# A change to a kernel

A Trainium2 kernel in raw Bass. Each change is traced through the code before it is run; then its result is given, and at the end why.

## The inputs

From the reference program:

~~~python
kernel_name = 'mk_metaformer_d1_conv_nhwc128_d1a0ff'
_drawn_inputs = setup_inputs
def setup_inputs(seed: int = 0):
    np.random.seed(seed)
    _w = jnp.asarray
    def _rec_inputs():
        import jax
        import jax.numpy as jnp
        _gk = jax.random.key(seed)
        x = -0.0002091 + 1 * jax.random.normal(jax.random.fold_in(_gk, 1), (16, 112, 112, 128), jnp.float32)
        return x
    x = _rec_inputs()
    def _L0_conv_setup():
        import jax, jax.numpy as jnp
        import numpy as np
        WS = 7
        NH = 8
        C = 128
        HS = C // NH
        def _rel_index(ws):
            coords = np.stack(np.meshgrid(np.arange(ws), np.arange(ws), indexing='ij'), 0).reshape(2, -1)
            rel = coords[:, :, None] - coords[:, None, :] + (ws - 1)
            return jnp.asarray(rel[0] * (2 * ws - 1) + rel[1])
        key = jax.random.key(seed)
        ks = jax.random.split(key, 6)
        B, H, W = (16, 112, 112)
        s = 0.02
        return {'x': jax.random.normal(ks[0], (B, H, W, C), jnp.float32), 'w_q': jax.random.normal(ks[1], (C, C), jnp.float32) * s, 'w_k': jax.random.normal(ks[2], (C, C), jnp.float32) * s, 'w_v': jax.random.normal(ks[3], (C, C), jnp.float32) * s, 'w_o': jax.random.normal(ks[4], (C, C), jnp.float32) * s, 'b_o': jnp.zeros((C,), jnp.float32), 'rel_bias': jax.random.normal(ks[5], ((2 * WS - 1) ** 2, NH), jnp.float32) * s}
    _L0_conv_all = _L0_conv_setup()
    _L0_conv_in = {k: v for k, v in _L0_conv_all.items() if k in ('w_q', 'w_k', 'w_v', 'w_o', 'b_o', 'rel_bias', )}
    del _L0_conv_all
    def _L0_ffn_setup():
        import jax, jax.numpy as jnp
        import numpy as np
        BN_EPS = 1e-05
        key = jax.random.key(seed)
        k1, k2, k3 = jax.random.split(key, 3)
        B, T, I, H = (64, 2048, 128, 128)
        x = jax.random.normal(k1, (B, T, I), dtype=jnp.float32)
        W = jax.random.normal(k2, (H, I), dtype=jnp.float32) * (1.0 / np.sqrt(I))
        V = jnp.linalg.qr(jax.random.normal(k3, (H, H), dtype=jnp.float32))[0]
        gamma = jnp.ones((H,), dtype=jnp.float32)
        beta = jnp.zeros((H,), dtype=jnp.float32)
        return {'x': x, 'W': W, 'V': V, 'gamma': gamma, 'beta': beta}
    _L0_ffn_all = _L0_ffn_setup()
    _L0_ffn_in = {k: v for k, v in _L0_ffn_all.items() if k in ('W', 'V', 'gamma', 'beta', )}
    del _L0_ffn_all
    return {
        "x": x,
        "L0_conv_w_q": _L0_conv_in["w_q"],
        "L0_conv_w_k": _L0_conv_in["w_k"],
        "L0_conv_w_v": _L0_conv_in["w_v"],
        "L0_conv_w_o": _L0_conv_in["w_o"],
        "L0_conv_b_o": _L0_conv_in["b_o"],
        "L0_conv_rel_bias": _L0_conv_in["rel_bias"],
        "L0_ffn_W": _L0_ffn_in["W"],
        "L0_ffn_V": _L0_ffn_in["V"],
        "L0_ffn_gamma": _L0_ffn_in["gamma"],
        "L0_ffn_beta": _L0_ffn_in["beta"],
    }
def setup_inputs(seed=0):
    import zlib
    import numpy as np
    out = dict(_drawn_inputs(seed))
    spreads = {'L0_conv_b_o': (0.0, 0.1), 'L0_ffn_gamma': (1.0, 0.556), 'L0_ffn_beta': (0.0, 0.414)}
    factors = {'L0_conv_w_q': 8.0,
     'L0_conv_w_k': 8.0,
     'L0_conv_w_v': 8.0,
     'L0_conv_w_o': 8.0,
     'L0_conv_rel_bias': 8.0}
    for name, (base, spread) in spreads.items():
        noise = np.random.default_rng([zlib.crc32(name.encode()), seed]).standard_normal(out[name].shape)
        drawn = base * np.exp(spread * noise) if base else spread * noise
        out[name] = jnp.asarray(drawn.astype(out[name].dtype))
    for name, factor in factors.items():
        out[name] = (out[name] * factor).astype(out[name].dtype)
    return out
~~~

## The kernel

This version passes the check below. Parts that the changes do not touch are left out, as marked.

~~~python
from contextlib import ExitStack
import concourse.bass as bass
from concourse import mybir
F32 = mybir.dt.float32
BF16 = mybir.dt.bfloat16
I32 = mybir.dt.int32
ALU = mybir.AluOpType
ACT = mybir.ActivationFunctionType
AX_X = mybir.AxisListType.X
C = 128
NH, HS = 8, 16
WS = 7
N = WS * WS
NW = 16
PW = WS * NW
ST = NW * N
HP = NH // 2
# ... lines 18 to 25 stand in the diff
HALF = ST // 2
CS = 4
NG = 4
WARM = 16
LN1_EPS, LN2_EPS, BN_EPS = 1e-6, 1e-5, 1e-5
# ... lines 31 to 40 stand in the diff
    if not (isinstance(value, int) and value <= 0):
        eng.wait_ge(semaphore, value)
def nth(half, par, ahead=0):
    return half + (par + ahead) // 2 + 1
def build(nc, images, x, w_q, w_k, w_v, w_o, b_o, rel_bias, ffn_w, ffn_wT, ffn_vT, gamma, beta, ident, x1_rec, out):
    NS = x.shape[0]
    with ExitStack() as ctx:
        def sb(name, shape, dt=F32):
            return ctx.enter_context(nc.sbuf_tensor(name, shape, dt))
        identity = sb("identity", [128, 128])
# ... lines 51 to 55 left out
def phase_a(nc, NS, x, w_q, w_k, w_v, w_o, b_o, rel_bias, ffn_wT, ident, x1_rec, identity, minus_half, acc1, acc2):
    with ExitStack() as ctx:
        def sb(name, shape, dt=F32):
            return ctx.enter_context(nc.sbuf_tensor(name, shape, dt))
        def sem(name):
            return ctx.enter_context(nc.semaphore(name))
        w_in = {k: sb(f"w{k}_in", [128, C]) for k in "qkvu"}
        center = sb("center", [128, 128])
        wq = sb("wq", [128, C])
        wk = sb("wk", [128, C])
        wv = sb("wv", [128, C])
        wu = sb("wu", [128, C])
# ... lines 68 to 82 stand in the diff
        eps = sb("eps", [PW, 2, WS])
        c32 = sb("c32", [PW, 2, WS])
        st = [sb(f"st{i}", [PW, 2, WS]) for i in range(5)]
        rs = sb("rs", [PW, 2, WS])
        xn = sb("xn", [PW, WS, C])
# ... lines 88 to 113 stand in the diff
        evac = {k: sem(f"{k}_evac") for k in ("xT", "k", "v", "q", "ot", "o", "x2T", "u")}
        s_psum = sem("s_psum")
        biased = sem("biased")
        max_ready = sem("max_ready")
        shifted = sem("shifted")
        t_psum = sem("t_psum")
        p_ready = sem("p_ready")
        av_psum = sem("av_psum")
        rden_ready = sem("rden_ready")
        on_ready = sem("on_ready")
        bn1_ready = sem("bn1_ready")
        bn2_ready = sem("bn2_ready")
        st_steps = sem("st_steps")
        rs_ready = sem("rs_ready")
        xn_ready = sem("xn_ready")
        acc1_done = sem("acc1_done")
        usq_ready = sem("usq_ready")
# ... lines 131 to 138 stand in the diff
                u -= 2
                if u < 0:
                    u += len(SHARED)
                    back = back - 1
                if isinstance(back, int) and back < -3:
# ... lines 144 to 150 stand in the diff
                body(s // 2, s % 2)
            with eng.Fori(2, NS // 2 - 2) as half:
                body(half, 0)
                body(half, 1)
            for s in range(NS - 4, NS + 3):
                body(s // 2, s % 2)
# ... lines 157 to 171 stand in the diff
                    at_least(sp, xn_ready, s + 2)
                    sp.dma_start(xs[1 - par][:, :, :], at_strip(x, s + 3)).then_inc(x_in[1 - par], 16)
                if exists(s - 1):
                    if exists(s - 3):
                        sp.wait_ge(rec_out[1 - par], 16 * nth(half, par, -3))
# ... lines 177 to 186 stand in the diff
            bodies(sp, body)
            for i in range(2):
                sp.wait_ge(rec_out[i], 16 * (NS // 2))
        @block.gpsimd
        def _(pool):
            nc.gpsimd.memset(bias_runs[:, :, :], 0.0).then_inc(setup, 1)
            nc.gpsimd.memset(minus_half[:, :, :], -0.5).then_inc(setup, 1)
# ... lines 194 to 204 stand in the diff
            def statistics(half, par):
                s = 2 * half + par
                if not (exists(s + 2) or exists(s - 2)):
                    return
                at_least(pool, evac["u"], 2 * (s - 2) if exists(s - 3) else 0)
                if exists(s + 2):
                    pool.wait_ge(bn1_ready, s + 3)
# ... lines 212 to 216 left out
                TT(st[0][:, :, :], halves[:, :, :, 0, 1], halves[:, :, :, 1, 1], ALU.subtract).then_inc(st_steps, 1)
                TT(st[1][:, :, :], halves[:, :, :, 0, 2], halves[:, :, :, 1, 2], ALU.add).then_inc(st_steps, 1)
                pool.wait_ge(st_steps, done + 1)
                TT(st[2][:, :, :], st[0][:, :, :], st[0][:, :, :], ALU.mult).then_inc(st_steps, 1)
                pool.wait_ge(st_steps, done + 2)
                TT(st[3][:, :, :], st[1][:, :, :], eps[:, :, :], ALU.add).then_inc(st_steps, 1)
                pool.wait_ge(st_steps, done + 3)
                TT(st[4][:, :, :], st[2][:, :, :], c32[:, :, :], ALU.mult).then_inc(st_steps, 1)
                pool.wait_ge(st_steps, done + 5)
                TT(st[3][:, :, :], st[3][:, :, :], st[4][:, :, :], ALU.add).then_inc(st_steps, 1)
                pool.wait_ge(st_steps, done + 6)
                TT(rs[:, :, :], st[3][:, :, :], minus_half[0:PW, :, :], ALU.pow).then_inc(rs_ready, 1)
            def body(half, par):
                s = 2 * half + par
                for d in range(DS):
                    if d == 0 and exists(s - 3):
                        pool.wait_ge(evac["u"], 2 * (s - 2))
                        at_least(pool, acc1_done, s - 3)
                        nc.gpsimd.tensor_tensor(acc1[:, :, :], acc1[:, :, :], rec[1 - par][:, :, C:REC],
                                                ALU.add).then_inc(acc1_done, 1)
                    if d == 1 and exists(s - 3):
                        pool.wait_ge(usq_ready, s - 2)
                        at_least(pool, acc2_done, s - 3)
                        nc.gpsimd.tensor_tensor(acc2[:, :, :], acc2[:, :, :], usq[:, :, :],
                                                ALU.add).then_inc(acc2_done, 1)
                    if d == 2:
                        statistics(half, par)
                    if d == 3 and exists(s + 2):
                        pool.wait_ge(rs_ready, s + 3)
                        at_least(pool, psum["xT"], 2 * (s + 2))
                        nc.gpsimd.tensor_tensor(xn[:, :, :], xs[par][:, :, :],
                                                rs[:, 0, :, None].to_broadcast([PW, WS, C]),
# ... lines 249 to 256 stand in the diff
        def _(pe):
            pe.wait_ge(consts, 16 * NCONST)
            pe.wait_ge(setup, NSETUP)
            pe.wait_ge(made, 2)
            for k, w in enumerate("qkvu"):
                nc.tensor.matmul(h_bank[k % 2][:, C * (k // 2):C * (k // 2) + C], center[:, :], w_in[w][:, :],
                                 start=True, stop=True).then_inc(centered, 1)
            pe.wait_ge(made, NMADE)
            def shared(s, par, use):
                what, part, rel, d, _ = SHARED[use]
                strip = s + rel
                if not exists(strip):
                    return
                dst = h_bank[use % 2]
                wait_bank(pe, s, use)
                lo, hi = TILES[part % 2]
                if what == "xT":
                    pe.wait_ge(xn_ready, strip + 1)
                    for t in range(lo, hi):
                        mm = nc.tensor.transpose(dst[:, (t - lo) * PW:(t - lo + 1) * PW], xn[:, t, :],
                                                 identity[0:PW, 0:PW])
                elif what in ("q", "k"):
                    if what == "k":
                        pe.wait_ge(evac["xT"], 2 * (strip + 1))
                    mm = nc.tensor.matmul(dst[:, 0:ST // 2], (wq if what == "q" else wk)[:, :],
                                          xT[:, part * NW // 2:(part + 1) * NW // 2, :], start=True, stop=True)
# ... lines 283 to 304 stand in the diff
                        mm = nc.tensor.transpose(dst[:, (t - lo) * PW:(t - lo + 1) * PW], rec[par][:, t, 0:C],
                                                 identity[0:PW, 0:PW])
                else:
                    pe.wait_ge(evac["x2T"], 2 * strip + part + 1)
                    for t in range(lo, hi):
                        mm = nc.tensor.matmul(dst[0:PW, (t - lo) * C:(t - lo + 1) * C], x2T[:, t * PW:(t + 1) * PW],
                                              wu[:, :], start=True, stop=True)
                mm.then_inc(psum[what], 1)
            def body(half, par):
                s = 2 * half + par
                for d in range(DS):
                    late = s if d >= 2 else s - 1
# ... lines 317 to 327 stand in the diff
                            shared(s, par, use)
                    if exists(s):
                        if d == 0:
# ... lines 331 to 363 stand in the diff
            bodies(pe, body)
        @block.scalar
        def _(act):
            def read_shared(half, par, use):
                s = 2 * half + par
                what, part, rel, d, _ = SHARED[use]
                strip = s + rel
# ... lines 371 to 377 stand in the diff
                    if part == 0:
                        at_least(act, psum["q"], 2 * strip)
                    ins = nc.scalar.activation(xT[:, :, lo * WS:hi * WS],
                                               src[:, 0:(hi - lo) * PW].rearrange("p (n w) -> p w n", w=NW), ACT.Copy)
                elif what == "k":
                    if part == 0:
                        at_least(act, s_psum, DS * (strip - 1))
                    ins = nc.scalar.activation(kT[1 - par][:, cols], src[:, 0:ST // 2], ACT.Copy)
                elif what == "q":
# ... lines 387 to 409 stand in the diff
                    ins = nc.scalar.activation(x2T[:, lo * PW:hi * PW], src[:, 0:(hi - lo) * PW], ACT.Copy)
                ins.then_inc(evac[what], 1)
            def body(half, par):
                s = 2 * half + par
                for d in range(DS):
                    late = s if d >= 2 else s - 1
                    b = DS * s + d - 2
# ... lines 417 to 428 stand in the diff
                        nc.scalar.activation(usq[:, :, :], rec[1 - par][:, :, C:REC], ACT.Square).then_inc(usq_ready, 1)
                    for use in range(len(SHARED)):
                        if SHARED[use][3:] == (d, 1):
                            read_shared(half, par, use)
            act.wait_ge(made, NMADE)
            bodies(act, body)
        @block.vector
        def _(dve):
# ... lines 437 to 473 stand in the diff
                if not exists(s + 3):
                    return
                if step == 0:
                    dve.wait_ge(x_in[1 - par], 16 * nth(half, par, 3))
                    at_least(dve, rs_ready, s + 2)
                lo, hi = TILES[step]
                for t in range(lo, hi):
                    ins = nc.vector.bn_stats(bn[1 - par][:, 0, t, :], xs[1 - par][:, t, :])
                if step == 1:
                    ins.then_inc(bn1_ready, 1)
            def ln2(s, par):
# ... lines 485 to 487 left out
                dve.wait_ge(evac["o"], 2 * (s - 1))
                for t in range(WS):
                    ins = nc.vector.bn_stats(bn[par][:, 1, t, :], rec[par][:, t, 0:C])
                ins.then_inc(bn2_ready, 1)
            def read_shared(half, par, use):
                s = 2 * half + par
                what, part, rel, d, _ = SHARED[use]
                strip = s + rel
                if what not in ("o", "u") or not exists(strip):
# ... lines 497 to 506 stand in the diff
                    if part == 0:
                        dve.wait_ge(rs_ready, s + 3)
                        at_least(dve, acc1_done, strip - 1)
                        at_least(dve, usq_ready, strip - 1)
                    nc.vector.tensor_tensor(rec[par][:, lo:hi, C:REC], src,
                                            rs[:, 1, lo:hi, None].to_broadcast([PW, hi - lo, C]),
                                            ALU.mult).then_inc(evac["u"], 1)
            def body(half, par):
                s = 2 * half + par
                for d in range(DS):
                    late = s if d >= 2 else s - 1
# ... lines 518 to 556 stand in the diff
    HC = COLS // HALVES
    CHUNKS = HALF // CS
    WCH = WARM // CS
    TOKENS = float(NS * ST)
    recs = x1_rec.rearrange("s p t c -> (s p t) c").rearrange("(g p u) c -> p g u c", g=NG, u=HALF)
    outs = out.rearrange("(g p u) c -> p g u c", g=NG, u=HALF)
    with ExitStack() as ctx:
        def sb(name, shape, dt=F32):
            return ctx.enter_context(nc.sbuf_tensor(name, shape, dt))
        def sem(name):
            return ctx.enter_context(nc.semaphore(name))
# ... lines 568 to 598 left out
        bank = [ctx.enter_context(nc.psum_tensor(f"bbank{i}", [128, 512], F32)) for i in range(8)]
        z_bank = [bank[0:2], bank[2:4]]
        yT_bank, p_bank = bank[4:6], bank[6:8]
# ... lines 602 to 649 left out
        def passes(eng, one_pass):
            one_pass(Pass(None))
            one_pass(Pass(0))
            eng.wait_ge(again_ready, 1)
            todo = eng.value_load(again[0:1, 0:1], min_val=0, max_val=1)
            with eng.If(todo != 0):
                with eng.Fori(1, SEGS) as p:
                    still = eng.value_load(again[0:1, 0:1], min_val=0, max_val=1)
                    with eng.If(still != 0):
                        one_pass(Pass(p))
                        eng.wait_ge(again_ready, p + 1)
                        eng.sem_inc(pass_ended, 1)
# ... lines 662 to 667 left out
        def _(sp):
            for dst, src in ((vT, ffn_vT), (g_col, gamma), (b_col, beta)):
                sp.dma_start(dst[:, :], src).then_inc(par_in, 16)
            def body(ps, q, k4):
                first = isinstance(q, int) and q == -1
                if has(ps, q + 2) or first:
                    for d in ((1, 2) if first else (2,)):
# ... lines 675 to 678 left out
                        else:
                            sp.wait_ge(yo_ready, CS * (ps.tail_base + (0 if starts else q + d - 3)))
                        sp.dma_start(xr[b][:, :, :, :],
                                     recs[:, :, bass.ds(CS * (ps.offset + q + d), CS), :]).then_inc(x_in[b], 16)
                if has(ps, q - 1) and not ps.warm:
                    par = (k4 - 1) % 2
                    sp.wait_ge(yo_ready, CS * (ps.tail_base + q))
                    sp.dma_start(outs[:, :, bass.ds(CS * (q - 1), CS), :], yo[par][:, :, :, :]).then_inc(out_done[par], 16)
            def one_pass(ps):
                bodies(sp, ps, body)
                if not ps.warm:
                    for par in range(2):
                        sp.wait_ge(out_done[par], 16 * (ps.p + 1) * (CHUNKS // 2))
                        sp.sem_inc(pass_written, 1)
            passes(sp, one_pass)
        @block.tensor
        def _(pe):
            pe.wait_ge(prep, 1)
            for k, acc in enumerate((acc1, acc2)):
                for t in range(WS):
                    mm = nc.tensor.matmul(p_bank[k][:, 0:1], acc[:, t, :], ones_col[:, :], start=(t == 0), stop=(t == WS - 1))
                mm.then_inc(prep_psum, 1)
            pe.wait_ge(par_in, 16 * 3)
            nc.tensor.transpose(yT_bank[0][:, 0:C], vT[:, :], identity[:, :]).then_inc(prep_psum, 1)
            pe.wait_ge(prep, 16)
            nc.tensor.transpose(yT_bank[1][:, 0:C], v_a[:, :], identity[:, :]).then_inc(prep_psum, 1)
# ... lines 705 to 709 left out
            def body(ps, q, k4):
                par = k4 % 2
                for k in range(CS):
# ... lines 713 to 716 left out
                    for h in range(HALVES):
                        if has(ps, q):
# ... lines 719 to 721 left out
                            nc.tensor.matmul(z_bank[h][k % 2][:, 0:HC], v_aT[:, :],
                                             y[:, (par * CS + k - 1) % (2 * CS), HC * h:HC * h + HC],
                                             start=False, stop=True, skip_group_check=True).then_inc(z_psum, 1)
# ... lines 725 to 728 left out
                    if not ps.warm and has(ps, q if k else q - 1):
                        done = CS * (ps.tail_base + q) + k
                        use = (k - 1) % 2
# ... lines 732 to 734 left out
                        for g in range(NG):
                            mm = nc.tensor.transpose(yT_bank[use][:, 128 * g:128 * g + 128],
                                                     y[:, (par * CS + k - 1) % (2 * CS), 128 * g:128 * g + 128],
                                                     identity[:, :])
                        mm.then_inc(yT_psum, 1)
            def one_pass(ps):
                bodies(pe, ps, body)
                if not ps.warm:
                    pe.wait_ge(dmax_ready, ps.p + 1)
                    nc.tensor.transpose(p_bank[0][0:1, 0:128], dmax[:, :], identity[:, :]).then_inc(dmax_psum, 1)
            passes(pe, one_pass)
        @block.scalar
        def _(act):
            def body(ps, q, k4):
# ... lines 749 to 751 left out
                for k in range(CS):
                    for h in range(HALVES):
                        idx = (CS * (ps.base + q) + k) * HALVES + h
                        act.wait_ge(z_psum, idx + 1)
                        nc.scalar.activation(y[:, par * CS + k, HC * h:HC * h + HC], z_bank[h][k % 2][:, 0:HC],
                                             ACT.Sigmoid, bias=c_col[:, :], scale=a_col[:, :]).then_inc(y_ready, 1)
# ... lines 758 to 768 left out
        def _(dve):
# ... lines 770 to 804 left out
            def body(ps, q, k4):
                if ps.warm:
                    return
                for k in range(CS):
# ... lines 809 to 813 left out
                    use = (k - 1) % 2
# ... lines 815 to 848 left out
def kernel(**inputs):
# ... lines 850 to 853 left out
    B, H, W, _ = x.shape
    NS = B * H * W // ST
    w_v = np.asarray(inputs["L0_conv_w_v"]).reshape(C, HP, 2, HS).transpose(0, 2, 3, 1).reshape(C, C)
    rel = np.asarray(inputs["L0_conv_rel_bias"]).T.reshape(NH, SIDE, SIDE).transpose(0, 2, 1)
# ... lines 858 to 874 left out
~~~

## The check

Each version is built for the chip and then run in the instruction-level simulator with its race detector on. The run must end, and the outputs must be finite and agree with the reference within bounds. A version can fail by a data race, a semaphore race, a deadlock, NaN or inf, wrong values, a read of memory that it has not written, or a refusal by the build. The simulator fills memory that was never written with NaN and refuses most reads of bytes that still belong to an earlier tile.

## Change 1, to the kernel above

~~~diff
--- before.py
+++ after.py
@@ -18,8 +18,10 @@
 SIDE = 2 * WS - 1
 RUN = (WS - 1) * SIDE + WS
 QR = 64 + N
+N2 = 2 * N
 HN = NH * N
 GP = 2
+WB = 2 * GP
 DS = NW // (2 * GP)
 VC = HS + 1
 REC = 2 * C
@@ -31,10 +33,10 @@
 SAME = 1e-6
 TINY = 1e-20
 TILES = [(0, 4), (4, 7)]
-SHARED = [("xT", 0, 1, 0, 0), ("xT", 1, 1, 0, 0), ("ot", 1, -1, 0, 1), ("o", 0, -2, 0, 1), ("o", 1, -2, 0, 1),
-          ("k", 0, 1, 1, 0), ("k", 1, 1, 1, 0), ("ot", 2, -1, 1, 1), ("x2T", 0, -2, 1, 1), ("x2T", 1, -2, 1, 1),
-          ("v", 0, 1, 2, 0), ("ot", 3, -1, 2, 1), ("v", 1, 1, 2, 1),
-          ("q", 0, 1, 3, 0), ("q", 1, 1, 3, 0), ("ot", 0, 0, 3, 1), ("u", 0, -2, 3, 1), ("u", 1, -2, 3, 1)]
+SHARED = [("xT", 0, 1, 0, 0), ("xT", 1, 1, 0, 0), ("o", 0, -2, 0, 1), ("o", 1, -2, 0, 1),
+          ("k", 0, 1, 1, 0), ("k", 1, 1, 1, 0), ("x2T", 0, -2, 1, 1), ("x2T", 1, -2, 1, 1),
+          ("v", 0, 1, 2, 0), ("v", 1, 1, 2, 1),
+          ("q", 0, 1, 3, 0), ("q", 1, 1, 3, 0), ("u", 0, -2, 3, 1), ("u", 1, -2, 3, 1)]
 def at_strip(dram, strip):
     return dram[bass.ds(strip, 1)].rearrange("s p t c -> (s p) t c")
 def at_least(eng, semaphore, value):
@@ -68,15 +70,9 @@
         wo = sb("wo", [128, C])
         mask = sb("mask", [128, 2])
         mask_raw = sb("mask_raw", [128, 2])
-        bo = sb("bo", [3, 4, C])
-        bo_r = sb("bo_r", [3, 4, C])
-        bo_t = sb("bo_t", [3, 4, C])
-        bo_hi = sb("bo_hi", [3, 4, C], BF16)
-        bo_mid = sb("bo_mid", [3, 4, C], BF16)
-        bo_parts = sb("bo_parts", [3, 4, C], BF16)
-        ones = sb("ones", [3, PW], BF16)
-        bias_runs = sb("bias_runs", [128, NH, WS * SIDE])
-        bias = sb("bias", [128, HN])
+        bo = sb("bo", [PW, C])
+        bias_runs = sb("bias_runs", [N2, HP, WS * SIDE])
+        bias = sb("bias", [N2, HP, N])
         xs = [sb(f"xs{i}", [PW, WS, C]) for i in range(2)]
         rec = [sb(f"rec{i}", [PW, WS, REC]) for i in range(2)]
         bn = [sb(f"bn{i}", [PW, 2, WS, 6]) for i in range(2)]
@@ -88,26 +84,27 @@
         usq = sb("usq", [PW, WS, C])
         xT = sb("xT", [C, NW, N])
         kT = [sb(f"kT{i}", [C, ST]) for i in range(2)]
-        qh = [[sb(f"qh{h}{i}", [C, ST]) for i in range(2)] for h in range(2)]
-        vv = sb("vv", [2 * N, 2, NW // 2, HP, VC])
-        va = [sb(f"va{i}", [2 * N, 2, 2, NW // 2, HP, VC]) for i in range(2)]
+        qB = [sb(f"qB{i}", [C, NW, 2, N]) for i in range(2)]
+        vv = sb("vv", [N2, NW // 2, NH, VC])
+        va = [sb(f"va{i}", [N2, 2, NW // 2, NH, VC]) for i in range(2)]
         oT = [sb(f"oT{i}", [C, N, NW]) for i in range(2)]
         x2T = sb("x2T", [C, ST])
-        lg = [sb(f"lg{i}", [QR, HP, GP, 2 * N]) for i in range(4)]
-        mx = [sb(f"mx{i}", [QR, NH * GP]) for i in range(2)]
-        pT = [sb(f"pT{i}", [2 * N, GP * HP * 2 * N]) for i in range(2)]
-        rden = [sb(f"rden{i}", [QR, NH * GP]) for i in range(2)]
-        on = [sb(f"on{i}", [QR, GP, C]) for i in range(2)]
+        lg = [sb(f"lg{i}", [N2, HP, WB, N]) for i in range(4)]
+        mx = [sb(f"mx{i}", [N2, HP * WB]) for i in range(2)]
+        pT = [sb(f"pT{i}", [N2, GP, HP, N2]) for i in range(2)]
+        rden = [sb(f"rden{i}", [QR, HP * WB]) for i in range(2)]
+        on = [sb(f"on{i}", [QR, WB, HP * HS]) for i in range(2)]
         s_bank = ctx.enter_context(nc.psum_tensor("s_bank", [128, HP, 512], F32))
         p_bank = ctx.enter_context(nc.psum_tensor("p_bank", [128, GP, 512], F32))
         h_bank = [ctx.enter_context(nc.psum_tensor(f"h_bank{i}", [128, 512], F32)) for i in range(2)]
         consts = sem("consts")
         setup = sem("setup")
         made = sem("made")
-        bo_steps = sem("bo_steps")
+        mask_made = sem("mask_made")
         centered = sem("centered")
         x_in = [sem("x_in0"), sem("x_in1")]
         x_kept = [sem("x_kept0"), sem("x_kept1")]
+        bo_added = sem("bo_added")
         va_in = [sem("va_in0"), sem("va_in1")]
         rec_out = [sem("rec_out0"), sem("rec_out1")]
         psum = {k: sem(f"{k}_psum") for k in ("xT", "k", "v", "q", "ot", "o", "x2T", "u")}
@@ -131,8 +128,6 @@
         acc2_done = sem("acc2_done")
         def exists(strip):
             return (not isinstance(strip, int)) or 0 <= strip < NS
-        def count(what, part, strip):
-            return DS * strip + part + 1 if what == "ot" else 2 * strip + part + 1
         def wait_bank(eng, s, use):
             u, back = use, s
             while True:
@@ -144,7 +139,7 @@
                     return
                 what, part, rel, _, _ = SHARED[u]
                 if exists(back + rel):
-                    eng.wait_ge(evac[what], count(what, part, back + rel))
+                    eng.wait_ge(evac[what], 2 * (back + rel) + part + 1)
                     return
         def bodies(eng, body):
             for s in range(-3, 4):
@@ -157,15 +152,19 @@
         block = ctx.enter_context(nc.Block())
         @block.sync
         def _(sp):
-            for dst, src in ((w_in["q"], w_q), (w_in["k"], w_k), (w_in["v"], w_v), (w_in["u"], ffn_wT), (wo, w_o),
+            for dst, src in ((w_in["q"], w_q), (w_in["k"], w_k), (w_in["v"], w_v), (w_in["u"], ffn_wT),
                              (identity, ident)):
                 sp.dma_start(dst[:, :], src).then_inc(consts, 16)
-            sp.dma_start(bo[:, :, :], b_o).then_inc(consts, 16)
+            for h in range(NH):
+                to = 64 * (h % 2) + HS * (h // 2)
+                sp.dma_start(wo[to:to + HS, :], w_o[HS * h:HS * h + HS, :]).then_inc(consts, 16)
+            sp.dma_start(bo[:, :], bass.AP(b_o.tensor, b_o.offset, [[0, PW], [1, C]])).then_inc(consts, 16)
             sp.wait_ge(setup, NSETUP)
-            for i in range(2):
+            for h in range(2):
                 for t in range(WS):
-                    src = bass.AP(rel_bias.tensor, rel_bias.offset + SIDE * t, [[1, WS], [SIDE ** 2, NH], [1, RUN]])
-                    sp.dma_start(bias_runs[64 * i + WS * t:64 * i + WS * t + WS, :, 0:RUN], src).then_inc(consts, 16)
+                    src = bass.AP(rel_bias.tensor, rel_bias.offset + SIDE ** 2 * h + SIDE * t,
+                                  [[1, WS], [2 * SIDE ** 2, HP], [1, RUN]])
+                    sp.dma_start(bias_runs[N * h + WS * t:N * h + WS * t + WS, :, 0:RUN], src).then_inc(consts, 16)
             def body(half, par):
                 s = 2 * half + par
                 if exists(s + 3):
@@ -177,10 +176,9 @@
                     sp.dma_start(rec[1 - par][:, :, 0:C], at_strip(x, s - 1)).then_inc(x_kept[1 - par], 16)
                 if exists(s + 1):
                     sp.wait_ge(evac["v"], 2 * (s + 2))
-                    for h in range(2):
-                        for i in range(2):
-                            sp.dma_start(va[1 - par][h * N:h * N + N, h, i, :, :, :],
-                                         vv[i * N:i * N + N, h, :, :, :]).then_inc(va_in[1 - par], 16)
+                    for i in range(2):
+                        sp.dma_start(va[1 - par][i * N:i * N + N, i, :, :, :],
+                                     vv[i * N:i * N + N, :, :, :]).then_inc(va_in[1 - par], 16)
                 if exists(s - 2):
                     sp.wait_ge(evac["u"], 2 * (s - 1))
                     sp.dma_start(at_strip(x1_rec, s - 2), rec[par][:, :, :]).then_inc(rec_out[par], 16)
@@ -194,11 +192,10 @@
             nc.gpsimd.memset(c32[:, :, :], C / 4.0).then_inc(setup, 1)
             nc.gpsimd.memset(eps[:, 0, :], C * LN1_EPS).then_inc(setup, 1)
             nc.gpsimd.memset(eps[:, 1, :], C * LN2_EPS).then_inc(setup, 1)
-            nc.gpsimd.memset(ones[:, :], 1.0).then_inc(setup, 1)
             for i in range(2):
-                nc.gpsimd.memset(va[i][:, :, :, :, :, :], 0.0).then_inc(setup, 1)
+                nc.gpsimd.memset(va[i][:, :, :, :, :], 0.0).then_inc(setup, 1)
                 nc.gpsimd.memset(bn[i][:, :, :, :], 1.0).then_inc(setup, 1)
-            nc.gpsimd.memset(vv[:, :, :, :, :], 1.0).then_inc(setup, 1)
+            nc.gpsimd.memset(vv[:, :, :, :], 1.0).then_inc(setup, 1)
             nc.gpsimd.memset(acc1[:, :, :], 0.0).then_inc(setup, 1)
             nc.gpsimd.memset(acc2[:, :, :], 0.0).then_inc(setup, 1)
             pool.wait_ge(setup, NSETUP)
@@ -249,8 +246,8 @@
                                                 ALU.mult).then_inc(xn_ready, 1)
                     if exists(s):
                         pool.wait_ge(max_ready, DS * s + d + 1)
-                        lv = lg[d][:, :, :, :].rearrange("p j g (h m) -> p (j g h) m", m=N)
-                        nc.gpsimd.tensor_tensor(lv, lv, mx[d % 2][:, :, None].to_broadcast([QR, NH * GP, N]),
+                        lv = lg[d][:, :, :, :].rearrange("p j w m -> p (j w) m")
+                        nc.gpsimd.tensor_tensor(lv, lv, mx[d % 2][:, :, None].to_broadcast([N2, HP * WB, N]),
                                                 ALU.subtract).then_inc(shifted, 1)
             bodies(pool, body)
         @block.tensor
@@ -283,22 +280,13 @@
                 elif what == "v":
                     for i in range(4):
                         pr = 4 * part + i
-                        mm = nc.tensor.matmul(dst[0:2 * N, :].rearrange("p (h q e) -> p h q e", h=2, q=4)[:, :, i, :],
-                                              xT[:, 2 * pr:2 * pr + 2, :], wv[:, :], start=True, stop=True)
-                elif what == "ot":
-                    b = DS * strip + part
-                    pe.wait_ge(on_ready, b + 1)
-                    for g in range(GP):
-                        mm = nc.tensor.transpose(dst[:, 128 * g:128 * g + QR], on[part % 2][:, g, :],
-                                                 identity[0:QR, 0:QR])
+                        mm = nc.tensor.matmul(dst[0:N2, i * C:(i + 1) * C], xT[:, 2 * pr:2 * pr + 2, :], wv[:, :],
+                                              start=True, stop=True)
                 elif what == "o":
                     pe.wait_ge(evac["ot"], DS * (strip + 1))
-                    nc.tensor.matmul(dst[0:PW, 0:(hi - lo) * C], ones[:, :], bo_parts[:, 0:hi - lo, :],
-                                     start=True, stop=False, skip_group_check=True)
                     for t in range(lo, hi):
                         mm = nc.tensor.matmul(dst[0:PW, (t - lo) * C:(t - lo + 1) * C],
-                                              oT[par][:, t * WS:(t + 1) * WS, :], wo[:, :], start=False,
-                                              stop=(t == hi - 1), skip_group_check=True)
+                                              oT[par][:, t * WS:(t + 1) * WS, :], wo[:, :], start=True, stop=True)
                 elif what == "x2T":
                     pe.wait_ge(evac["o"], 2 * strip + part + 1)
                     for t in range(lo, hi):
@@ -317,11 +305,15 @@
                     b = DS * s + d - 2
                     if exists(late):
                         pe.wait_ge(shifted, b + 1)
-                        at_least(pe, on_ready, b)
-                        for g in reversed(range(GP)):
+                        for g in range(GP):
+                            if g == 0:
+                                at_least(pe, on_ready, b)
+                            else:
+                                at_least(pe, evac["ot"], b - 1)
                             for j in range(HP):
-                                mm = nc.tensor.transpose(p_bank[0:2 * N, g, 128 * j:128 * j + QR],
-                                                         lg[(d - 2) % 4][:, j, g, :], identity[0:QR, 0:QR])
+                                mm = nc.tensor.transpose(p_bank[0:N2, g, 128 * j:128 * j + N2],
+                                                         lg[(d - 2) % 4][:, j, 2 * g:2 * g + 2, :],
+                                                         identity[0:N2, 0:N2])
                         mm.then_inc(t_psum, 1)
                     for use in range(len(SHARED)):
                         if SHARED[use][3:] == (d, 0):
@@ -331,33 +323,41 @@
                             pe.wait_ge(evac["q"], 2 * (s + 1))
                             pe.wait_ge(evac["k"], 2 * (s + 1))
                         at_least(pe, biased, DS * s + d)
-                        for h in range(2):
-                            for g in range(GP):
-                                for i in range(2):
-                                    w = 2 * GP * d + 2 * g + i
-                                    for j in range(HP):
-                                        mm = nc.tensor.matmul(
-                                            s_bank[64 * i:64 * i + N, j, 2 * N * g + N * h:2 * N * g + N * h + N],
-                                            qh[h][par][32 * j:32 * j + 32, N * w:N * w + N],
-                                            kT[par][32 * j:32 * j + 32, N * w:N * w + N],
-                                            start=True, stop=True, skip_group_check=True, tile_position=(32 * j, 64 * i))
+                        for i in range(WB):
+                            w = WB * d + i
+                            for j in range(HP):
+                                mm = nc.tensor.matmul(s_bank[0:N2, j, N * i:N * i + N],
+                                                      qB[par][32 * j:32 * j + 32, w, :, :],
+                                                      kT[par][32 * j:32 * j + 32, N * w:N * w + N],
+                                                      start=True, stop=True, tile_position=(32 * j, 0))
                         mm.then_inc(s_psum, 1)
                     if exists(late):
                         pe.wait_ge(p_ready, b + 1)
                         if d == 2:
-                            pe.wait_ge(va_in[par], 16 * 4 * nth(half, par))
+                            pe.wait_ge(va_in[par], 16 * 2 * nth(half, par))
                         vals = va[par if d >= 2 else 1 - par]
                         for g in range(GP):
                             for j in range(HP):
-                                for i in range(2):
-                                    col = ((g * HP + j) * 2 + i) * N
-                                    mm = nc.tensor.matmul(
-                                        p_bank[64 * i:64 * i + (N if i else 64), 0,
-                                               (g * HP + j) * 2 * VC:(g * HP + j + 1) * 2 * VC],
-                                        pT[d % 2][:, col:col + (N if i else 64)],
-                                        vals[:, :, i, GP * ((d - 2) % 4) + g, j, :],
-                                        start=True, stop=True, skip_group_check=True, tile_position=(0, 64 * i))
+                                for h in range(2):
+                                    rows = N if h else 64
+                                    dst = p_bank[64 * h:64 * h + rows, 0, 0:WB * HP * VC]\
+                                        .rearrange("p (w e) -> p w e", w=WB)
+                                    mm = nc.tensor.matmul(dst[:, 2 * g:2 * g + 2, VC * j:VC * j + VC],
+                                                          pT[d % 2][:, g, j, N * h:N * h + rows],
+                                                          vals[:, :, GP * ((d - 2) % 4) + g, 2 * j + h, :],
+                                                          start=True, stop=True, tile_position=(0, 64 * h))
                         mm.then_inc(av_psum, 1)
+                    if exists(s if d == 3 else s - 1):
+                        if not exists(late):
+                            pe.wait_ge(on_ready, b)
+                            pe.wait_ge(evac["ot"], b - 1)
+                        for i in range(WB):
+                            for h in range(2):
+                                rows = slice(64 * h, 64 * h + N)
+                                mm = nc.tensor.matmul(p_bank[64 * h:64 * h + 64, 1, N * i:N * i + N],
+                                                      on[(d + 1) % 2][rows, i, :], identity[rows, rows],
+                                                      start=True, stop=True, tile_position=(64 * h, 64 * h))
+                        mm.then_inc(psum["ot"], 1)
                     for use in range(len(SHARED)):
                         if SHARED[use][3:] == (d, 1):
                             shared(s, par, use)
@@ -371,7 +371,7 @@
                 if what in ("o", "u") or not exists(strip):
                     return
                 src = h_bank[use % 2]
-                act.wait_ge(psum[what], count(what, part, strip))
+                act.wait_ge(psum[what], 2 * strip + part + 1)
                 lo, hi = TILES[part % 2]
                 cols = slice(part * (ST // 2), (part + 1) * (ST // 2))
                 if what == "xT":
@@ -387,23 +387,17 @@
                     if part == 0:
                         at_least(act, s_psum, DS * (strip - 1))
                     for h in range(2):
-                        ins = nc.scalar.activation(qh[h][1 - par][:, cols], src[:, 0:ST // 2], ACT.Copy,
+                        ins = nc.scalar.activation(qB[1 - par][:, part * NW // 2:(part + 1) * NW // 2, h, :],
+                                                   src[:, 0:ST // 2].rearrange("p (w n) -> p w n", n=N), ACT.Copy,
                                                    scale=mask[:, h:h + 1])
                 elif what == "v":
                     if part == 0:
                         if exists(strip - 1):
-                            act.wait_ge(va_in[par], 16 * 4 * nth(half, par))
+                            act.wait_ge(va_in[par], 16 * 2 * nth(half, par))
                         at_least(act, av_psum, DS * (strip - 1))
                     ins = nc.scalar.activation(
-                        vv[:, :, 4 * part:4 * part + 4, :, 0:HS].rearrange("p h q j d -> p h (q j) d"),
-                        src[0:2 * N, :].rearrange("p (h e d) -> p h e d", h=2, d=HS), ACT.Copy)
-                elif what == "ot":
-                    if part == 0:
-                        at_least(act, psum["o"], 2 * (strip - 1))
-                    dst = oT[par if rel == 0 else 1 - par][:, :, 2 * GP * part:2 * GP * part + 2 * GP]
-                    ins = nc.scalar.activation(
-                        dst.rearrange("p n w -> p w n"),
-                        src[:, 0:256].rearrange("p (w n) -> p w n", n=64)[:, :, 0:N], ACT.Copy)
+                        vv[:, 4 * part:4 * part + 4, :, 0:HS].rearrange("p q e d -> p (q e) d"),
+                        src[0:N2, :].rearrange("p (e d) -> p e d", d=HS), ACT.Copy)
                 else:
                     if part == 0:
                         at_least(act, psum["u"], 2 * strip)
@@ -417,12 +411,20 @@
                     if exists(late):
                         act.wait_ge(t_psum, b + 1)
                         at_least(act, av_psum, b - 1)
-                        nc.scalar.activation(pT[d % 2][:, :].rearrange("p (w n) -> p w n", n=N),
-                                             p_bank[0:2 * N, :, :].rearrange("p g (w n) -> p (g w) n", n=64)[:, :, 0:N],
+                        nc.scalar.activation(pT[d % 2][:, :, :, :].rearrange("p g j n -> p (g j) n"),
+                                             p_bank[0:N2, :, :].rearrange("p g (j n) -> p (g j) n", n=128)[:, :, 0:N2],
                                              ACT.Exp).then_inc(p_ready, 1)
                     for use in range(len(SHARED)):
                         if SHARED[use][3:] == (d, 0):
                             read_shared(half, par, use)
+                    if exists(s if d == 3 else s - 1):
+                        act.wait_ge(psum["ot"], b)
+                        if d == 3:
+                            at_least(act, psum["o"], 2 * (s - 1))
+                        dst = oT[par if d == 3 else 1 - par][:, :, WB * ((d - 3) % 4):WB * ((d - 3) % 4) + WB]
+                        nc.scalar.activation(dst.rearrange("p n w -> p w n"),
+                                             p_bank[:, 1, 0:WB * N].rearrange("p (w n) -> p w n", n=N),
+                                             ACT.Copy).then_inc(evac["ot"], 1)
                     if d == 0 and exists(s - 3):
                         act.wait_ge(evac["u"], 2 * (s - 2))
                         at_least(act, acc2_done, s - 3)
@@ -437,37 +439,22 @@
             dve.wait_ge(consts, 16 * NCONST)
             root = float(C) ** 0.5
             nc.vector.tensor_scalar(center[:, :], identity[:, :], -1.0 / C, root, ALU.add, ALU.mult).then_inc(made, 1)
-            nc.vector.tensor_copy(bias[:, :].rearrange("p (h t r) -> p h t r", h=NH, t=WS),
+            nc.vector.tensor_copy(bias[:, :, :].rearrange("p h (t r) -> p h t r", t=WS),
                                   bias_runs[:, :, :].rearrange("p h (t r) -> p h t r", t=WS)[:, :, ::-1, WS - 1::-1])\
                 .then_inc(made, 1)
-            nc.vector.memset(s_bank[:, :, :], 0.0).then_inc(made, 1)
             for h in range(2):
                 nc.vector.tensor_reduce(mask_raw[:, h:h + 1],
                                         identity[:, :].rearrange("p (j h d) -> p h j d", h=2, d=HS)[:, h, :, :],
-                                        mybir.AxisListType.XY, ALU.max).then_inc(bo_steps, 1)
-            dve.wait_ge(bo_steps, 2)
+                                        mybir.AxisListType.XY, ALU.max).then_inc(mask_made, 1)
+            dve.wait_ge(mask_made, 2)
             nc.vector.tensor_scalar(mask[:, :], mask_raw[:, :], float(HS) ** -0.5, None, ALU.mult).then_inc(made, 1)
-            nc.vector.tensor_copy(bo_hi[:, :, :], bo[:, :, :]).then_inc(bo_steps, 1)
-            dve.wait_ge(bo_steps, 3)
-            nc.vector.tensor_tensor(bo_r[:, :, :], bo[:, :, :], bo_hi[:, :, :], ALU.subtract).then_inc(bo_steps, 1)
-            dve.wait_ge(bo_steps, 4)
-            nc.vector.tensor_copy(bo_mid[:, :, :], bo_r[:, :, :]).then_inc(bo_steps, 1)
-            dve.wait_ge(bo_steps, 5)
-            nc.vector.tensor_tensor(bo_r[:, :, :], bo_r[:, :, :], bo_mid[:, :, :], ALU.subtract).then_inc(bo_steps, 1)
-            dve.wait_ge(bo_steps, 6)
-            nc.vector.tensor_scalar(bo_r[:, :, :], bo_r[:, :, :], identity[0:3, 2:3], None, ALU.mult).then_inc(bo_steps, 1)
-            nc.vector.tensor_scalar(bo_t[:, :, :], bo_mid[:, :, :], identity[0:3, 1:2], None, ALU.mult).then_inc(bo_steps, 1)
-            dve.wait_ge(bo_steps, 8)
-            nc.vector.tensor_tensor(bo_r[:, :, :], bo_r[:, :, :], bo_t[:, :, :], ALU.add).then_inc(bo_steps, 1)
-            dve.wait_ge(bo_steps, 9)
-            nc.vector.tensor_scalar(bo_t[:, :, :], bo_hi[:, :, :], identity[0:3, 0:1], None, ALU.mult).then_inc(bo_steps, 1)
-            dve.wait_ge(bo_steps, 10)
-            nc.vector.tensor_tensor(bo_parts[:, :, :], bo_r[:, :, :], bo_t[:, :, :], ALU.add).then_inc(made, 1)
             dve.wait_ge(centered, 4)
             nc.vector.tensor_copy(wq[:, :], h_bank[0][:, 0:C]).then_inc(made, 1)
             nc.vector.tensor_copy(wk[:, :], h_bank[1][:, 0:C]).then_inc(made, 1)
-            nc.vector.tensor_copy(wv[:, :].rearrange("c (h j d) -> c h j d", h=2, d=HS),
-                                  h_bank[0][:, C:2 * C].rearrange("c (h d j) -> c h j d", h=2, d=HS)).then_inc(made, 1)
+            for h in range(2):
+                nc.vector.tensor_copy(wv[:, :].rearrange("c (j h d) -> c h d j", h=2, d=HS)[:, h, :, :],
+                                      h_bank[0][:, C + 64 * h:C + 64 * h + 64].rearrange("c (d j) -> c d j", d=HS))\
+                    .then_inc(made, 1)
             nc.vector.tensor_copy(wu[:, :], h_bank[1][:, C:2 * C]).then_inc(made, 1)
             def ln1(half, par, step):
                 s = 2 * half + par
@@ -497,10 +484,10 @@
                     return
                 lo, hi = TILES[part]
                 src = h_bank[use % 2][0:PW, 0:(hi - lo) * C].rearrange("p (t c) -> p t c", c=C)
-                dve.wait_ge(psum[what], count(what, part, strip))
+                dve.wait_ge(psum[what], 2 * strip + part + 1)
                 if what == "o":
                     if part == 0:
-                        dve.wait_ge(x_kept[par], 16 * nth(half, par, -2))
+                        dve.wait_ge(bo_added, s - 1)
                     nc.vector.tensor_tensor(rec[par][:, lo:hi, 0:C], src, rec[par][:, lo:hi, 0:C],
                                             ALU.add).then_inc(evac["o"], 1)
                 else:
@@ -518,39 +505,43 @@
                     b = DS * s + d
                     if d == 1:
                         ln2(s, par)
+                    if d == 2 and exists(s - 1):
+                        dve.wait_ge(x_kept[1 - par], 16 * nth(half, par, -1))
+                        nc.vector.tensor_tensor(rec[1 - par][:, :, 0:C], rec[1 - par][:, :, 0:C],
+                                                bo[:, None, :].to_broadcast([PW, WS, C]), ALU.add).then_inc(bo_added, 1)
                     if d >= 2:
                         ln1(half, par, d - 2)
                     if exists(s):
                         dve.wait_ge(s_psum, b + 1)
                         at_least(dve, t_psum, b - 3)
                         nc.vector.tensor_tensor(lg[d][:, :, :, :],
-                                                s_bank[0:QR, :, 0:GP * 2 * N].rearrange("p j (g e) -> p j g e", g=GP),
-                                                bias[0:QR, :].rearrange("p (j e) -> p j e", j=HP)[:, :, None, :]
-                                                .to_broadcast([QR, HP, GP, 2 * N]), ALU.add).then_inc(biased, 1)
+                                                s_bank[0:N2, :, 0:WB * N].rearrange("p j (w m) -> p j w m", w=WB),
+                                                bias[:, :, None, :].to_broadcast([N2, HP, WB, N]),
+                                                ALU.add).then_inc(biased, 1)
                     if exists(late):
                         dve.wait_ge(av_psum, b - 1)
                         at_least(dve, on_ready, b - 3)
-                        heads = p_bank[0:QR, 0, 0:GP * NH * VC].rearrange("p (e v) -> p e v", v=VC)
+                        heads = p_bank[0:QR, 0, 0:WB * HP * VC].rearrange("p (e v) -> p e v", v=VC)
                         nc.vector.reciprocal(rden[d % 2][:, :], heads[:, :, HS]).then_inc(rden_ready, 1)
                         dve.wait_ge(rden_ready, b - 1)
                         at_least(dve, psum["ot"], b - 3)
-                        nc.vector.tensor_tensor(on[d % 2][:, :, :].rearrange("p g (e v) -> p (g e) v", v=HS),
+                        nc.vector.tensor_tensor(on[d % 2][:, :, :].rearrange("p w (j v) -> p (w j) v", v=HS),
                                                 heads[:, :, 0:HS],
-                                                rden[d % 2][:, :, None].to_broadcast([QR, GP * NH, HS]),
+                                                rden[d % 2][:, :, None].to_broadcast([QR, HP * WB, HS]),
                                                 ALU.mult).then_inc(on_ready, 1)
                     if exists(s):
                         dve.wait_ge(biased, b + 1)
                         at_least(dve, shifted, b - 1)
                         nc.vector.tensor_reduce(mx[d % 2][:, :],
-                                                lg[d][:, :, :, :].rearrange("p j g (h m) -> p (j g h) m", m=N),
+                                                lg[d][:, :, :, :].rearrange("p j w m -> p (j w) m"),
                                                 AX_X, ALU.max).then_inc(max_ready, 1)
                     for use in range(len(SHARED)):
                         if SHARED[use][3:] == (d, 1):
                             read_shared(half, par, use)
             bodies(dve, body)
-NCONST = 7 + 2 * WS
-NSETUP = 13
-NMADE = 9
+NCONST = 6 + NH + 2 * WS
+NSETUP = 12
+NMADE = 8
 def phase_b(nc, NS, SEGS, x1_rec, ffn_vT, gamma, beta, out, identity, minus_half, acc1, acc2):
     COLS = 128 * NG
     HALVES = 2
~~~

### Trace

1. The diff in order.
 - Constants: `N2 = 98`, `WB = 4`; `SHARED` loses four "ot" entries (18 to 14).
 - Buffers: `bo` becomes [112,128]; `bias_runs` and `bias` become [98,4,...]; `qB` replaces `qh`; `vv`, `va`, `lg`, `mx`, `pT` and `on` are reshaped. `mask_made` and `bo_added` are new.
 - `count` goes, giving `2 * strip + part + 1`.
 - sync: `wo` loads per head, `bo` is broadcast, bias DMAs are split by head parity, and there are two `va` DMAs per strip.
 - gpsimd: the `ones` memset goes; the shift uses the new shapes.
 - tensor: v, o, transposes, QK and AV change; a new "ot" stage writes `p_bank[:, 1]`.
 - scalar: q, v and exp change; "ot" evacuation moves out of `read_shared`.
 - vector: setup is trimmed, `bo` is added to `rec`, and views change.
 - `NCONST`, `NSETUP`, `NMADE` change.

2. Do the setup counts agree? consts: four `w_in` plus identity is 5, eight `wo`, one `bo`, fourteen bias: 28 = 6 + 8 + 14. setup: `bias_runs`, `minus_half`, `c32`, two `eps`, two `va`, two `bn`, `vv`, two `acc`: 12. made: center, bias, mask, wq, wk, two wv, wu: 8. PE's early `made` 2 is center plus bias, and mask comes third on the same queue. Closed.

3. Are the smaller shapes in space? qB is 2 x 6272 bytes against 4 x 3136; `vv` 4352, each `va` 8704, each `lg` 3136, each `pT` 3136 all stand as before. `bias_runs` shrinks and the bo pieces go. No growth worth summing. PSUM stays 4 + 2 + 2 banks.

4. Do the permutations match? `w_v` columns arrive as (h,d,j). The copy writes `wv` column 32j+16h+d, so head 2j+h is natural in `vv`. `on` row 64h+n holds, per window, (j v), and "ot" output partition is 64h+16j+v. `to = 64 * (h % 2) + HS * (h // 2)` puts w_o rows of head 2j+h at 64h+16j, covering all 128 rows. The mask selects rows 32j+16h+d in qB. These agree.

5. Bias: the source offset `SIDE ** 2 * h + SIDE * t` with head step 338. The last address is 169+78+6+1014+84 = 1351, inside 8*169 = 1352. Partition 49h+7t+k is the query row of head 2j+h, matching s_bank rows (h n). The reversed copy is unchanged per head. `bo` reads 128 elements from the start of `b_o`; the host-side shape of `b_o` is left out, but the old load gave it directly as a bias source.

6. QK: `s_bank[0:N2, j, N*i:N*i+N]` takes lhsT [32,(2,49)] and rhs [32,49]. i = 0..3 fills columns 0..195 on partitions 0..97, exactly what vector reads with `0:WB * N`. So the dropped `s_bank` memset is not needed. Row tiles 32j go to separate banks j. Closed.

7. Softmax and AV. `lg` is (h n), j, w, m; `mx` has 16 columns, (j w). Transpose g, j gives (w' m) by (h n), 98 by 98, at 128j; four fit a bank. Exp reads columns 0:98 of each and nothing unwritten. AV: lhsT for h=0 takes columns 0..63 so partitions 0..63 are all written; h=1 takes 49..97 into 64..112. Vector reads 0:113, all written. Rows 49..63 are sums of positive exponentials, thus finite reciprocals. `vals` is [98,2,17], block diagonal: `va[i*N..., i]` with zeros from the memset elsewhere. Destination `[:, 2g:2g+2, 17j:17j+17]` in a width of 68 ends at 272. Vector's (e v) view gives e = (w j), 16, as `rden` has. Closed.

8. Bank 0 order. Transposes of block b wait `on_ready` b, so AV of b-1 has been read. AV b waits `p_ready` b+1. The next transposes wait `on_ready` b+1. No overlap of engines.

9. Bank 1 order. At PE body (s,d), b = 4s+d-2. Transpose g=1 waits `evac["ot"]` b-1, so block b-2 has left. Exp b then reads. "ot" of block b-1 is written after `p_ready` b+1. Trips: s=0,d=2: b=0, no waits, no ot. d=3: b=1, `on_ready` 1, ot of block 0 from `on[0]`, written by vector at d=2 into `on[d % 2]`. s=1,d=0: b=2, waits evac 1. Middle s=10,d=1: b=39, waits `on_ready` 39 and evac 38, ot of block 38 from `on[0]`; block 38 was produced at d=0. Last, s=NS=256, d=2: no `late`, explicit waits `on_ready` 1024 and evac 1023, ot of block 1023. All ordered.

10. Does "ot" collide with itself? Tiles (0,0) and (64,64) are two row tiles in one bank. The Trainium skill's PSUM page quotes the vendor that different row tiles may not share a bank at once, yet its measured error is for one bank × quadrant. Here h=0 writes quadrants 0–1 and h=1 quadrants 2–3, each quadrant always by the same row tile. On the measured rule it is clean; some doubt remains over a stricter check by bank.

11. ACT evacuation: `act.wait_ge(psum["ot"], b)` is block b-1. At d=3 it goes to `oT[par]` windows 0..3 after `psum["o"]` 2(s-1), the last reader of strip s-2. At d=0,1,2 windows 4, 8, 12 of `oT[1-par]`. "o" waits `evac["ot"]` 4(s-1), reached at body s-1, d=2. `on` reuse waits `psum["ot"]` b-3 on vector, block b-4. Closed.

12. Is there a cycle? PE at d needs vector's `on` from d-1 and ACT's ot evacuation from d-1. ACT evacuates after its exp at d, and PE supplies ot after that exp. Vector at d needs QK and AV of PE at d, both before PE's (d,1) uses. Every edge points backward.

13. `wait_bank` with 14 entries: an even length keeps alternation, and list order equals issue order (0,0),(0,1),(1,0) and so on. v0 in bank 0 waits x2T0; v1 waits x2T1; next strip's xT0 waits u0. Closed.

14. `bo_added`: at body s,d=2 vector waits `x_kept[1-par]` for strip s-1. At s=10, half 5: nth(5,0,-1) = 5, five odd strips 1..9. SP issues that load in body s after `rec_out` of s-3, whose `evac["u"]` came at body s-1,d=3; no dependence on vector's body s. "o" of strip s-2 waits `bo_added` s-1, made in body s-1. Gpsimd and ACT read only columns C:REC of that buffer. Closed.

15. `va_in`: two DMAs, 32 per strip, waits `16 * 2 * nth`, both readers updated. ACT's v waits `av_psum` 4s before overwriting, so strip s-1's `va` is read before SP's copy. Closed.

16. Operand legality: new lhsT forms [32,2,49] and the transpose input [98,2,49] are contiguous runs of 98; v already takes such an lhsT in matmul. Starts of 0, 32j and 64h suit the tile positions. The builder's shape check of a transpose with two free dims is not visible.

17. No fault was found. The riskiest access is "ot" sharing bank 1 with the transposes, closed by `at_least(pe, evac["ot"], b - 1)` and `pe.wait_ge(p_ready, b + 1)`. Residual doubt is the two row tiles in one bank and the three-dim transpose input. Forecast: the version passes.

Verdict before the run: it passes the check (chance of passing: 85 in 100).

### Result

The version passed the check. It also gave the right result on a Trainium2 chip.

## Why change 1 passed

A near version read memory that it had not written, or went out of bounds:

~~~text
RuntimeError: Attempt to read data for psum tensor p_bank (id: 2) accessed memory that's partially uninitialized
~~~

From that version to this one (the hunks that bear on the fault; 12 others are left out):

~~~diff
--- before.py
+++ after.py
@@ -352,13 +340,25 @@
                             for j in range(HP):
                                 for h in range(2):
-                                    dst = p_bank[64 * h:64 * h + N, 0, 0:WB * HP * VC]\
+                                    rows = N if h else 64
+                                    dst = p_bank[64 * h:64 * h + rows, 0, 0:WB * HP * VC]\
                                         .rearrange("p (w e) -> p w e", w=WB)
                                     mm = nc.tensor.matmul(dst[:, 2 * g:2 * g + 2, VC * j:VC * j + VC],
-                                                          pT[d % 2][:, g, j, N * h:N * h + N],
+                                                          pT[d % 2][:, g, j, N * h:N * h + rows],
                                                           vals[:, :, GP * ((d - 2) % 4) + g, 2 * j + h, :],
                                                           start=True, stop=True, tile_position=(0, 64 * h))
                         mm.then_inc(av_psum, 1)
+                    if exists(s if d == 3 else s - 1):
+                        if not exists(late):
+                            pe.wait_ge(on_ready, b)
+                            pe.wait_ge(evac["ot"], b - 1)
+                        for i in range(WB):
+                            for h in range(2):
+                                rows = slice(64 * h, 64 * h + N)
+                                mm = nc.tensor.matmul(p_bank[64 * h:64 * h + 64, 1, N * i:N * i + N],
+                                                      on[(d + 1) % 2][rows, i, :], identity[rows, rows],
+                                                      start=True, stop=True, tile_position=(64 * h, 64 * h))
+                        mm.then_inc(psum["ot"], 1)
                     for use in range(len(SHARED)):
-                        if SHARED[use][3:] == (d, 2):
+                        if SHARED[use][3:] == (d, 1):
                             shared(s, par, use)
             bodies(pe, body)
~~~

The easiest place to break is the gap between heads in bank 0 of `p_bank`. Vector reads `p_bank[0:QR, 0, 0:WB * HP * VC]`, that is partitions 0 to 112 and columns 0 to 271, through the view `heads`: the `reciprocal` takes column 16 of each group of 17 and the multiply takes the other sixteen. The odd head's output starts at partition 64, and a head has only 49 query rows, so partitions 49 to 63 belong to no needed result.

Here `rows = N if h else 64` makes the even-head AV matmul write partitions 0 to 63. The odd one writes 64 to 112, so the read is covered. The extra 15 rows come from `pT` columns 49 to 63, which exist, and `on_ready` consumers use only `on` rows 0 to 48 and 64 to 112.

The near version wrote `p_bank[64 * h:64 * h + N, 0, ...]` from `pT[..., N * h:N * h + N]`, leaving partitions 49 to 63 without AV output. Its transposes are not printed; if they are those of this version, they fill columns 0 to 97, 128 to 225 and 256 to 353 there, so 98 to 127 and 226 to 255 stay unwritten. That fits "partially uninitialized". The message names `p_bank` but no instruction; the reader is likely the `reciprocal` or the multiply on `heads`. The rule, that every byte such a vector read covers must have been written, comes from the message and the stated check.

The trace in hindsight. The forecast was right. Step 7 decided it: "h=0 takes columns 0..63 so partitions 0..63 are all written", followed by vector's 0:113 read, is exactly the coverage the near version lacked.

Step 9's "b=0, no waits" is false: at s=0, d=2 tensor still meets `shifted` 1, `biased` 2, `p_ready` 1 and `va_in` 32; only the `at_least` guards on `on_ready` and `evac["ot"]` vanish.

The result settles the doubts of steps 10 and 16: the two row tiles in one bank, in different quadrants, passed and ran right on the chip, and the three-dimensional transpose input was accepted. Step 5's `b_o` layout rested on left-out host lines; the correct result supports it. Step 17 named the sharing of bank 1 riskiest and held it closed by two waits; removing those waits was not run.

To carry over. When a matmul's output is split over partition groups with a gap, and a later engine reads across the gap in one access, check that some write covers the gap's partitions in every column read.
